# Order of waits in the load queue's group loop, and the ScalarE exponential's place in the group schedule

A Trainium2 kernel in raw Bass, reviewed for correctness before it was run.

## The reference

~~~python
import numpy as np
import jax
import jax.numpy as jnp
def _softmax(x, axis=-1):
    return jax.nn.softmax(x, axis=axis)
def _gelu(x):
    return jax.nn.gelu(x, approximate=True)
def _silu(x):
    return jax.nn.silu(x)
def _sigmoid(x):
    return jax.nn.sigmoid(x)
def _layernorm(x, axis=-1, eps=1e-05):
    m = jnp.mean(x, axis=axis, keepdims=True)
    v = jnp.var(x, axis=axis, keepdims=True)
    return (x - m) / jnp.sqrt(v + eps)
def _scatter_add(tgt, idx, src, axis=0):
    return tgt.at[idx].add(src)
def _segment_sum(src, seg, n):
    return jax.ops.segment_sum(src, seg, n)
kernel_name = 'mk_conv_preact_d1_conv_nchw64_r2_faa51e'
def setup_inputs(seed: int=0):
    np.random.seed(seed)
    _w = jnp.asarray
    def _rec_inputs():
        import jax
        import jax.numpy as jnp
        _gk = jax.random.key(seed)
        x = 7.22e-05 + 1 * jax.random.normal(jax.random.fold_in(_gk, 1), (32, 32, 32, 32), jnp.float32)
        return x
    x = _rec_inputs()
    def _L0_conv_setup():
        import jax, jax.numpy as jnp
        import numpy as np
        PS = 8
        E = 8
        def patchify(x, ps):
            B, C, h, w = x.shape
            nv, nh = (h // ps, w // ps)
            xp = jnp.pad(x, ((0, 0), (0, 0), (1, 1), (1, 1)))
            k = ps + 2
            iv = jnp.arange(nv)[:, None] * ps + jnp.arange(k)[None, :]
            ih = jnp.arange(nh)[:, None] * ps + jnp.arange(k)[None, :]
            win = xp[:, :, iv[:, None, :, None], ih[None, :, None, :]]
            return win.reshape(B * nv * nh, C, k, k)
        def unpatchify(y, h, w, ps):
            y = y[:, :, 1:-1, 1:-1]
            nv, nh = (h // ps, w // ps)
            C = y.shape[1]
            p = y.reshape(-1, C, nv * nh, ps * ps)
            B = p.shape[0]
            p = p.transpose(0, 1, 3, 2)
            p = p.reshape(B, C, ps, ps, nv, nh)
            p = p.transpose(0, 1, 4, 2, 5, 3)
            return p.reshape(B, C, h, w)
        key = jax.random.key(seed)
        k1, k2, k3 = jax.random.split(key, 3)
        C = 32
        x = jax.random.normal(k1, (32, C, 32, 32), dtype=jnp.float32)
        Wg = jax.random.normal(k2, (C, E), dtype=jnp.float32) * 0.05
        bg = jnp.zeros((E,), dtype=jnp.float32)
        Wexp = jax.random.normal(k3, (E, C, C, 3, 3), dtype=jnp.float32) * 0.05
        bexp = jnp.zeros((E, C), dtype=jnp.float32)
        return {'x': x, 'Wg': Wg, 'bg': bg, 'Wexp': Wexp, 'bexp': bexp}
    _L0_conv_all = _L0_conv_setup()
    _L0_conv_in = {k: v for k, v in _L0_conv_all.items() if k in ('Wg', 'bg', 'Wexp', 'bexp')}
    del _L0_conv_all
    return {'x': x, 'L0_conv_Wg': _L0_conv_in['Wg'], 'L0_conv_bg': _L0_conv_in['bg'], 'L0_conv_Wexp': _L0_conv_in['Wexp'], 'L0_conv_bexp': _L0_conv_in['bexp']}
def reference(x, L0_conv_Wg, L0_conv_bg, L0_conv_Wexp, L0_conv_bexp):
    import jax
    import jax.numpy as jnp
    def _L0_conv_ref(x, Wg, bg, Wexp, bexp):
        import jax, jax.numpy as jnp
        import numpy as np
        PS = 8
        E = 8
        def patchify(x, ps):
            B, C, h, w = x.shape
            nv, nh = (h // ps, w // ps)
            xp = jnp.pad(x, ((0, 0), (0, 0), (1, 1), (1, 1)))
            k = ps + 2
            iv = jnp.arange(nv)[:, None] * ps + jnp.arange(k)[None, :]
            ih = jnp.arange(nh)[:, None] * ps + jnp.arange(k)[None, :]
            win = xp[:, :, iv[:, None, :, None], ih[None, :, None, :]]
            return win.reshape(B * nv * nh, C, k, k)
        def unpatchify(y, h, w, ps):
            y = y[:, :, 1:-1, 1:-1]
            nv, nh = (h // ps, w // ps)
            C = y.shape[1]
            p = y.reshape(-1, C, nv * nh, ps * ps)
            B = p.shape[0]
            p = p.transpose(0, 1, 3, 2)
            p = p.reshape(B, C, ps, ps, nv, nh)
            p = p.transpose(0, 1, 4, 2, 5, 3)
            return p.reshape(B, C, h, w)
        B, C, H, W = x.shape
        v_pad = PS - H % PS
        h_pad = PS - W % PS
        x = jnp.pad(x, ((0, 0), (0, 0), (0, v_pad), (0, h_pad)))
        h, w = (x.shape[2], x.shape[3])
        patched = patchify(x, PS)
        feat = patched.mean(axis=(2, 3))
        logits = feat @ Wg + bg
        probs = jax.nn.softmax(logits, axis=-1)
        routing = jax.nn.one_hot(jnp.argmax(logits, axis=-1), E, dtype=probs.dtype) * probs
        def expert(w_, b_):
            y = jax.lax.conv_general_dilated(patched, w_, (1, 1), 'SAME', dimension_numbers=('NCHW', 'OIHW', 'NCHW'))
            return jax.nn.relu(y + b_[None, :, None, None])
        outs = jax.vmap(expert)(Wexp, bexp)
        combined = jnp.einsum('ne,encij->ncij', routing, outs)
        y = unpatchify(combined, h, w, PS)
        return y[:, :, :H, :W]
    def _gn(v, G=32, eps=1e-05):
        B_, C_, H_, W_ = v.shape
        g = v.reshape(B_, G, C_ // G, H_, W_)
        m = jnp.mean(g, axis=(2, 3, 4), keepdims=True)
        s = jnp.var(g, axis=(2, 3, 4), keepdims=True)
        return ((g - m) / jnp.sqrt(s + eps)).reshape(v.shape)
    def _ln_c(v, eps=1e-06):
        m = jnp.mean(v, axis=1, keepdims=True)
        s = jnp.var(v, axis=1, keepdims=True)
        return (v - m) / jnp.sqrt(s + eps)
    def _ln_t(v, eps=1e-05):
        m = jnp.mean(v, axis=-1, keepdims=True)
        s = jnp.var(v, axis=-1, keepdims=True)
        return (v - m) / jnp.sqrt(s + eps)
    def _to_tokens(v):
        B_, C_, H_, W_ = v.shape
        return v.reshape(B_, C_, H_ * W_).transpose(0, 2, 1)
    def _from_tokens(t, like):
        B_, C_, H_, W_ = like.shape
        return t.transpose(0, 2, 1).reshape(B_, C_, H_, W_)
    x = x + _L0_conv_ref(_gn(x), L0_conv_Wg, L0_conv_bg, L0_conv_Wexp, L0_conv_bexp)
    return x
_drawn_inputs = setup_inputs
def setup_inputs(seed=0):
    import zlib
    import numpy as np
    out = dict(_drawn_inputs(seed))
    spreads = {'L0_conv_bg': (0.0, 0.1), 'L0_conv_bexp': (0.0, 0.8)}
    factors = {}
    for name, (base, spread) in spreads.items():
        noise = np.random.default_rng([zlib.crc32(name.encode()), seed]).standard_normal(out[name].shape)
        drawn = base * np.exp(spread * noise) if base else spread * noise
        out[name] = jnp.asarray(drawn.astype(out[name].dtype))
    for name, factor in factors.items():
        out[name] = (out[name] * factor).astype(out[name].dtype)
    return out
~~~

## The kernel before

This version deadlocked:

~~~text
DeadlockException: Deadlock detected!
simulate(): machine quiescent with 8 timeline(s) still parked — deadlock:
  core 0 I-117: parked on SemWait { wait: SyncWait { sync_type: semaphore, id: 122, ant_name: Some("windows_ready"), wait_mode: sem_ge_reg, wait_value: None, wait_reg: Some("SP_tmp_114") }, receive_overhead_ns: 0 }
  core 0 I-1419: parked on SemWait { wait: SyncWait { sync_type: semaphore, id: 144, ant_name: Some("z_ready"), wait_mode: sem_ge_reg, wait_value: None, wait_reg: Some("PE_tmp_1416") }, receive_overhead_ns: 12 }
  core 0 I-251: parked on SemWait { wait: SyncWait { sync_type: semaphore, id: 124, ant_name: Some("sums_ready"), wait_mode: sem_ge_reg, wait_value: None, wait_reg: Some("Pool_tmp_248") }, receive_overhead_ns: 8 }
  core 0 I-3290: parked on DeviceAcquire { device: Engine { engine: DVE, component: WAIT_STAGE }, role: OTHER, parts: DeviceParts { mask: 65535, mode: 0 } }
  core 0 I-573: parked on SemWait { wait: SyncWait { sync_type: semaphore, id: 137, ant_name: Some("exp_done"), wait_mode: sem_ge_reg, wait_value: None, wait_reg: Some("DVE_tmp_556") }, receive_overhead_ns: 7 }
  core 0 I-575: parked on DeviceAcquire { device: Engine { engine: DVE, component: WAIT_STAGE }, role: OTHER, parts: DeviceParts { mask: 65535, mode: 0 } }
  core 0 I-863: parked on SemWait { wait: SyncWait { sync_type: semaphore, id: 145, ant_name: Some("blocks_done"), wait_mode: sem_ge_reg, wait_value: None, wait_reg: Some("Activation_tmp_860") }, receive_overhead_ns: 8 }
[cut]
~~~

~~~python
from contextlib import ExitStack
import concourse.bass as bass
from concourse import mybir
B, C, H, W = 32, 32, 32, 32
E, TAPS, PS = 8, 3, 8
NB = 5
NP = NB * NB
GI, GROUPS = 4, B // 4
GN = GI * NP
PIX = PS * PS
WIN = PS + 2
PITCH = NB * PS + 2
KROWS = PS * WIN
KC = TAPS * C + 1
NW = TAPS * C
WG = C // 16
PARTS = 3
LOT, LOTS = NB, NP // NB
CH = 5
CHUNKS = [(t, min(CH, NW - t)) for t in range(0, NW, CH)]
WARM_UP = 10
C_ID, C_OWN, C_PATCH, C_CODE, C_END = 0, 128, 256, 256 + NP, 384 + NP
ROUTING_AT = {4: "turn", 5: "logits", 9: "select"}
def group_order(has_next):
    chunks = [("chunk", c) for c in range(len(CHUNKS))] if has_next else []
    order = []
    for n in range(NP):
        order.append(("conv", n))
        if has_next and n in ROUTING_AT:
            order.append((ROUTING_AT[n],))
        if n > max(ROUTING_AT) and len(chunks) > 3:
            order.append(chunks.pop(0))
            if n % 5 == 4:
                order.append(chunks.pop(0))
        if n >= LOT and n % LOT == 3:
            order.append(("blocks", n // LOT - 1))
    order.append(("blocks", LOTS - 1))
    order += chunks
    return order + [("channels", 0), ("channels", 1)]
def build(nc, x, wg, bg, wexp, bexp, consts, out):
    fp32, bf16 = mybir.dt.float32, mybir.dt.bfloat16
    ALU, ACT, AX = mybir.AluOpType, mybir.ActivationFunctionType, mybir.AxisListType
    with ExitStack() as ctx:
        def sb(name, shape, dt=fp32):
            return ctx.enter_context(nc.sbuf_tensor(name, shape, dt))
        def bank(name, banks=1):
            return ctx.enter_context(nc.psum_tensor(name, [128, 512 * banks], fp32))
        def sem(name):
            return ctx.enter_context(nc.semaphore(name))
        XG = [sb(f"XG{u}", [128, GN, KROWS]) for u in range(2)]
        WS = [sb(f"WS{u}", [128, GN, NW]) for u in range(2)]
        XR = [sb(f"XR{u}", [128, GI, 256]) for u in range(2)]
        XN = sb("XN", [128, PITCH * PITCH])
        WIND = sb("WIND", [128, NP * WIN * WIN])
        Y = sb("Y", [PIX, GI, NP * C])
        Z = [sb(f"Z{i}", [128, LOT, PIX]) for i in range(2)]
        KEPT = sb("KEPT", [64, GI, 4, C * 4])
        WP = sb("WP", [128, C, TAPS, KC], bf16)
        BT = sb("BT", [128, WG])
        CONST = sb("CONST", [128, C_END])
        IDB = sb("IDB", [128, 128], bf16)
        WGT = sb("WGT", [C, E])
        BG = sb("BG", [128, E])
        STATS = sb("STATS", [128, GROUPS, 12])
        MV = sb("MV", [128, GROUPS, 2])
        VAR, ROOT, RSTD, NEWT = (sb(n, [128, GROUPS]) for n in ("VAR", "ROOT", "RSTD", "NEWT"))
        SUMS = sb("SUMS", [128, NP])
        FEAT = [sb(f"FEAT{u}", [128, C]) for u in range(2)]
        FEATT = sb("FEATT", [C, GN])
        LOGIT, LMINUS, LEXP, LCODE = (sb(n, [128, E]) for n in ("LOGIT", "LMINUS", "LEXP", "LCODE"))
        LMAX, LSUM, LPICK, PROB = (sb(n, [128, 1]) for n in ("LMAX", "LSUM", "LPICK", "PROB"))
        HOT = sb("HOT", [128, 128], bf16)
        PSEL = sb("PSEL", [128, NP])
        HOTT = sb("HOTT", [128, GN], bf16)
        PB = [sb(f"PB{u}", [128, NP]) for u in range(2)]
        XALL = WS[1][:].rearrange("p n w -> p (n w)")[:, 0:GROUPS * H * W].rearrange("p (g f) -> p g f", g=GROUPS)
        XC = WIND[:, 0:H * W]
        ident = CONST[:, C_ID:C_ID + 128]
        WROW = WG * TAPS * KC
        spare = XG[1][:].rearrange("p n k -> p (n k)")
        WR = spare[:, 0:WG * C * 9]
        W0 = spare[:, 1024:1024 + WROW]
        WPART = spare[:, 2048:2048 + PARTS * WROW // 2].bitcast(bf16).rearrange("p (t f) -> p t f", t=PARTS)
        conv_bank = [bank(f"conv_bank{i}") for i in range(2)]
        chunk_bank = [bank(f"chunk_bank{i}") for i in range(2)]
        channels_bank = [bank(f"channels_bank{i}") for i in range(2)]
        blocks_bank = bank("blocks_bank", 2)
        FIRST_BANKS = chunk_bank + conv_bank
        parts_dram = nc.dram_tensor("weight_parts", (PARTS, 128, WROW), bf16).ap()
        windows_dram = [nc.dram_tensor(f"windows{u}", (GI * C * NP, WIN * WIN), fp32).ap() for u in range(2)]
        sums_dram = [nc.dram_tensor(f"sums{u}", (GI * C, NP), fp32).ap() for u in range(2)]
        x_loaded = [sem(f"x_loaded{g}") for g in range(GROUPS)]
        xc_loaded = sem("xc_loaded")
        w_loaded, bias_loaded, small_loaded = sem("w_loaded"), sem("bias_loaded"), sem("small_loaded")
        parts_split, parts_written, wp_loaded = sem("parts_split"), sem("parts_written"), sem("wp_loaded")
        pads_set, ones_set, pool_chain = sem("pads_set"), sem("ones_set"), sem("pool_chain")
        chain = sem("chain")
        var_ready, root_ready, normalised = sem("var_ready"), sem("root_ready"), sem("normalised")
        windows_ready, windows_written = sem("windows_ready"), sem("windows_written")
        sums_ready, sums_written, feat_loaded = sem("sums_ready"), sem("sums_written"), sem("feat_loaded")
        first_sums_written, first_feat_loaded = sem("first_sums_written"), sem("first_feat_loaded")
        xg_loaded = [sem(f"xg_loaded{u}") for u in range(2)]
        residual_loaded = [sem(f"residual_loaded{u}") for u in range(2)]
        turned, feat_ready, logits_done = sem("turned"), sem("feat_ready"), sem("logits_done")
        centred, exp_done = sem("centred"), sem("exp_done")
        onehot_ready, select_done, select_copied = sem("onehot_ready"), sem("select_done"), sem("select_copied")
        chunk_done, chunk_copied = sem("chunk_done"), sem("chunk_copied")
        conv_done, z_ready = sem("conv_done"), sem("z_ready")
        blocks_done, blocks_copied = sem("blocks_done"), sem("blocks_copied")
        pool_go, pe_go, sp_go, kept_ready = sem("pool_go"), sem("pe_go"), sem("sp_go"), sem("kept_ready")
        channels_done, out_ready, out_stored = sem("channels_done"), sem("out_ready"), sem("out_stored")
        NCH = len(CHUNKS)
        x_rows = x.rearrange("(g b) c h w -> g (b c) (h w)", b=GI)
        x_rows_all = x.rearrange("b c h w -> (b c) (h w)")
        x_quarters = x.rearrange("b c (v r) w -> (c v) b (r w)", v=4)
        out_quarters = out.rearrange("b c (v r) w -> (c v) b (r w)", v=4)
        block = ctx.enter_context(nc.Block())
        @block.sync
        def _(sp):
            sp.dma_start(XALL[:, 0, :], x_rows[0]).then_inc(x_loaded[0], 16)
            sp.dma_start(WR, wexp.rearrange("e (g c) i h w -> (e g) (c i h w)", c=WG)).then_inc(w_loaded, 16)
            sp.dma_start(BT[:], bexp.rearrange("e (g c) -> (e g) c", c=WG)).then_inc(bias_loaded, 16)
            for g in range(1, 5):
                sp.dma_start(XALL[:, g, :], x_rows[g]).then_inc(x_loaded[g], 16)
            def write_windows(g, u):
                sp.wait_ge(windows_ready, g + 1)
                sp.dma_start(windows_dram[u].rearrange("(p k) w -> p (k w)", k=NP), WIND[:]
                             ).then_inc(windows_written, 16)
            def read_patches(u):
                for ky in range(TAPS):
                    sp.dma_start(XG[u][ky * C:(ky + 1) * C],
                                 windows_dram[u].rearrange("(n j) w -> j n w", j=C)[:, :, ky * WIN:ky * WIN + KROWS]
                                 ).then_inc(xg_loaded[u], 16)
            def quarters(g, u):
                sp.dma_start(XR[u][:], x_quarters[:, bass.ds(g * GI, GI), :]).then_inc(residual_loaded[u], 16)
            write_windows(0, 0)
            sp.wait_ge(windows_written, 16)
            read_patches(0)
            for g in range(5, GROUPS):
                sp.dma_start(XALL[:, g, :], x_rows[g]).then_inc(x_loaded[g], 16)
            quarters(0, 0)
            write_windows(1, 1)
            def group(g, u, has_next, has_second, i):
                if has_next:
                    sp.wait_ge(windows_written, g * 16 + 32)
                if has_second:
                    sp.wait_ge(sums_ready, g + 2)
                    sp.sem_inc(sp_go, 1)
                    sp.dma_start(XC, x_rows_all[bass.ds((g + 2) * GI * C, GI * C), :]).then_inc(xc_loaded, 16)
                if has_next:
                    read_patches(1 - u)
                    sp.wait_ge(out_stored, g * 32 + 16)
                    quarters(g + 1, 1 - u)
                if has_second:
                    write_windows(g + 2, u)
                for q in range(2):
                    sp.wait_ge(out_ready, g * 2 + q + 1)
                    sp.dma_start(out_quarters[:, bass.ds(g * GI + 2 * q, 2), :],
                                 XR[u][:, 2 * q:2 * q + 2, :]).then_inc(out_stored, 16)
            sp.sem_inc(out_stored, 16)
            with sp.Fori(0, 3) as i:
                for u in range(2):
                    group(i * 2 + u, u, True, True, i)
            group(6, 0, True, False, 3)
            group(7, 1, False, False, 3)
            sp.wait_ge(out_stored, 16 + 32 * GROUPS)
        @block.gpsimd
        def _(pool):
            steps = [0]
            def then_next(ins):
                steps[0] += 1
                ins.then_inc(pool_chain, 1)
                pool.wait_ge(pool_chain, steps[0])
            def split_weights():
                pool.wait_ge(pads_set, 1)
                pool.wait_ge(w_loaded, 16)
                raw = WR.rearrange("p (c i k x) -> p c k i x", c=WG, i=C, k=TAPS)
                w0 = W0.rearrange("p (c x m) -> p c x m", c=WG, x=TAPS)
                for kx in range(TAPS):
                    nc.gpsimd.tensor_copy(w0[:, :, kx, 0:TAPS * C].rearrange("p c (k i) -> p c k i", k=TAPS),
                                          raw[:, :, :, :, kx])
                pool.wait_ge(bias_loaded, 16)
                then_next(nc.gpsimd.tensor_copy(w0[:, :, 0, TAPS * C], BT[:]))
                then_next(nc.gpsimd.tensor_copy(WPART[:, 0, :], W0))
                then_next(nc.gpsimd.tensor_tensor(W0, W0, WPART[:, 0, :], ALU.subtract))
                then_next(nc.gpsimd.tensor_copy(WPART[:, 1, :], W0))
                then_next(nc.gpsimd.tensor_tensor(W0, W0, WPART[:, 1, :], ALU.subtract))
                nc.gpsimd.tensor_copy(WPART[:, 2, :], W0).then_inc(parts_split, 1)
            def features(g, u):
                pool.wait_ge(sums_ready, g + 1)
                pool.sem_inc(pool_go, 1)
                pool.dma_start(sums_dram[u], SUMS[:]).then_inc(sums_written, 16)
                pool.wait_ge(sums_written, g * 16)
                pool.sem_inc(pool_go, 1)
                pool.dma_start(FEAT[u][0:GN], sums_dram[u].rearrange("p k -> (p k)").rearrange("(n j) -> n j", j=C)
                               ).then_inc(feat_loaded, 16)
            def crop(g):
                done = 0
                for lot in range(LOTS):
                    pool.wait_ge(blocks_copied, g * LOTS + lot + 1)
                    pool.sem_inc(pool_go, 1)
                    whole = (lot + 1) * LOT * C // NP
                    for b in range(GI):
                        kept = nc.gpsimd.tensor_copy(
                            bass.AP(KEPT, b * 16 * C + done * 4, [[GI * 16 * C, PIX], [4 * C, 4], [1, 4 * (whole - done)]]
                                    ).rearrange("p h (c v) -> p h c v", v=4),
                            bass.AP(Y, b * NP * C + done * NP,
                                    [[GI * NP * C, PIX], [1, 4], [NP, whole - done], [NB, 4]]))
                        if lot == LOTS - 1:
                            kept.then_inc(kept_ready, 1)
                    done = whole
            split_weights()
            pool.wait_ge(parts_split, 1)
            nc.gpsimd.memset(XG[0][TAPS * C:KC], 1.0).then_inc(ones_set, 1)
            features(1, 1)
            pool.wait_ge(parts_written, 16)
            nc.gpsimd.memset(XG[1][TAPS * C:KC], 1.0).then_inc(ones_set, 1)
            with pool.Fori(0, (GROUPS - 2) // 2) as i:
                for u in range(2):
                    pool.wait_ge(feat_loaded, (i * 2 + u) * 16 + 16)
                    pool.sem_inc(pool_go, 1)
                    features(i * 2 + u + 2, u)
                    crop(i * 2 + u)
            crop(GROUPS - 2)
            crop(GROUPS - 1)
        @block.vector
        def _(dve):
            steps = [0]
            def then_next(ins):
                steps[0] += 1
                ins.then_inc(chain, 1)
                dve.wait_ge(chain, steps[0])
            def restart_chain():
                dve.sem_clear(chain)
                steps[0] = 0
            def statistics(first, end, turn):
                for g in range(first, end):
                    dve.wait_ge(x_loaded[g], 16)
                    for h in range(2):
                        last = nc.vector.bn_stats(STATS[:, g, 6 * h:6 * h + 6], XALL[:, g, 512 * h:512 * (h + 1)])
                then_next(last)
                for g in range(first, end):
                    last = nc.vector.bn_aggr(MV[:, g, :], STATS[:, g, :])
                then_next(last)
                r, t, v = (a[:, first:end] for a in (RSTD, NEWT, VAR))
                nc.vector.tensor_scalar(v, MV[:, first:end, 1], 1e-5, None, ALU.add).then_inc(var_ready, 1)
                dve.wait_ge(root_ready, turn)
                then_next(nc.vector.reciprocal(r, ROOT[:, first:end]))
                then_next(nc.vector.tensor_tensor(t, r, r, ALU.mult))
                then_next(nc.vector.tensor_tensor(t, t, v, ALU.mult))
                then_next(nc.vector.tensor_scalar(t, t, -0.5, 1.5, ALU.mult, ALU.add))
                then_next(nc.vector.tensor_tensor(r, r, t, ALU.mult))
            def normalise(g, rows):
                inside = bass.AP(XN, PITCH + 1, [[PITCH * PITCH, 128], [PITCH, H], [1, W]])
                nc.vector.tensor_scalar(inside, rows.rearrange("p (h w) -> p h w", w=W),
                                        MV[:, bass.ds(g, 1), 0], RSTD[:, bass.ds(g, 1)],
                                        ALU.subtract, ALU.mult).then_inc(normalised, 1)
                dve.wait_ge(normalised, g + 1)
            def windows(g, first, end):
                size = NB * WIN * WIN
                for vi in range(first, end):
                    last = nc.vector.tensor_copy(
                        WIND[:, vi * size:(vi + 1) * size].rearrange("p (h r s) -> p h r s", h=NB, r=WIN),
                        bass.AP(XN, vi * PS * PITCH, [[PITCH * PITCH, 128], [PS, NB], [PITCH, WIN], [1, WIN]]))
                if end == NB:
                    last.then_inc(windows_ready, 1)
            def sums(g):
                dve.wait_ge(windows_ready, g + 1)
                if isinstance(g, int) and g == 1:
                    dve.wait_ge(first_sums_written, 16)
                elif not isinstance(g, int):
                    dve.wait_ge(sums_written, (g - 1) * 16)
                nc.vector.tensor_reduce(SUMS[:], WIND[:].rearrange("p (k w) -> p k w", k=NP),
                                        AX.X, ALU.add).then_inc(sums_ready, 1)
            def turn(g):
                dve.wait_ge(turned, g + 1)
                nc.vector.tensor_copy(FEATT[:], chunk_bank[0][0:C, 0:GN]).then_inc(feat_ready, 1)
            def routing(g):
                dve.wait_ge(logits_done, g + 1)
                then_next(nc.vector.scalar_tensor_tensor(LOGIT[0:GN], chunk_bank[0][0:GN, 128:128 + E],
                                                         1.0 / (WIN * WIN), BG[0:GN], ALU.mult, ALU.add))
                then_next(nc.vector.tensor_reduce(LMAX[0:GN], LOGIT[0:GN], AX.X, ALU.max))
                nc.vector.tensor_scalar(LMINUS[0:GN], LOGIT[0:GN], LMAX[0:GN], None,
                                        ALU.subtract).then_inc(centred, 1)
                dve.wait_ge(centred, g + 1)
                then_next(nc.vector.scalar_tensor_tensor(LCODE[0:GN], LMINUS[0:GN], 0.0,
                                                         CONST[0:GN, C_CODE:C_CODE + E], ALU.is_ge, ALU.mult))
                then_next(nc.vector.tensor_reduce(LPICK[0:GN], LCODE[0:GN], AX.X, ALU.min))
                nc.vector.tensor_scalar(HOT[0:GN], CONST[0:GN, C_CODE:C_CODE + 128], LPICK[0:GN], None, ALU.is_equal)
                dve.wait_ge(exp_done, g + 1)
                then_next(nc.vector.reciprocal(PROB[0:GN], LSUM[0:GN]))
                nc.vector.tensor_scalar(PSEL[0:GN], CONST[0:GN, C_PATCH:C_PATCH + NP], PROB[0:GN], None,
                                        ALU.mult).then_inc(onehot_ready, 1)
            def selection(g, u):
                dve.wait_ge(select_done, g + 1)
                nc.vector.tensor_copy(HOTT[:], chunk_bank[1][:, 0:GN])
                nc.vector.tensor_copy(PB[u][:], chunk_bank[1][:, 128:128 + NP]).then_inc(select_copied, 1)
            def weigh(g, u, lot):
                dve.wait_ge(conv_done, g * LOTS + lot + 1)
                prob = bass.AP(PB[u], lot * LOT, [[NP, 128], [1, LOT], [0, PIX]])
                nc.vector.scalar_tensor_tensor(Z[lot % 2][:],
                                               conv_bank[lot % 2][:, 0:LOT * PIX].rearrange("p (n s) -> p n s", s=PIX),
                                               0.0, prob, ALU.max, ALU.mult).then_inc(z_ready, 1)
            def residual(g, u, q, i):
                dve.wait_ge(residual_loaded[u], 16 * (i + 1))
                dve.wait_ge(channels_done, g * 2 + q + 1)
                cells = XR[u][:, 2 * q:2 * q + 2, :].rearrange("p b (r h s) -> p (b r) h s", h=4, s=PS)
                blocks = channels_bank[q][:].rearrange("p (h r s) -> p r h s", h=4, s=PS)
                nc.vector.tensor_tensor(cells, blocks, cells, ALU.add).then_inc(out_ready, 1)
            for n, region in enumerate((W0, XN[:], HOT[:], WP[:])):
                nc.vector.memset(region, 0.0).then_inc(pads_set, 1)
            statistics(0, 1, 1)
            dve.wait_ge(pads_set, 4)
            normalise(0, XALL[:, 0, :])
            windows(0, 0, NB)
            sums(0)
            dve.wait_ge(small_loaded, 16 * 3)
            nc.vector.tensor_copy(IDB[:], ident)
            statistics(1, 2, 2)
            turn(0)
            routing(0)
            selection(0, 0)
            dve.wait_ge(windows_written, 16)
            normalise(1, XALL[:, 1, :])
            windows(1, 0, NB)
            sums(1)
            statistics(2, GROUPS, 3)
            restart_chain()
            def group(g, u, has_next, has_second, i):
                if has_next:
                    turn(g + 1)
                    routing(g + 1)
                weigh(g, u, 0)
                if has_next:
                    selection(g + 1, 1 - u)
                if has_second:
                    dve.wait_ge(xc_loaded, g * 16 + 16)
                    normalise(g + 2, XC)
                weigh(g, u, 1)
                if has_second:
                    windows(g + 2, 0, NB)
                weigh(g, u, 2)
                if has_second:
                    sums(g + 2)
                for lot in range(3, LOTS):
                    weigh(g, u, lot)
                for q in range(2):
                    residual(g, u, q, i)
                restart_chain()
            with dve.Fori(0, 3) as i:
                for u in range(2):
                    group(i * 2 + u, u, True, True, i)
            group(6, 0, True, False, 3)
            group(7, 1, False, False, 3)
        @block.scalar
        def _(act):
            def root(first, end, turn):
                act.wait_ge(var_ready, turn)
                nc.scalar.activation(ROOT[:, first:end], VAR[:, first:end], ACT.Sqrt).then_inc(root_ready, 1)
            def exponent(g):
                act.wait_ge(centred, g + 1)
                nc.scalar.activation(LEXP[0:GN], LMINUS[0:GN], ACT.Exp, accum_out=LSUM[0:GN]).then_inc(exp_done, 1)
            def chunk(g, u, c, banks=chunk_bank):
                t, n = CHUNKS[c]
                act.wait_ge(chunk_done, g * NCH + c + 1)
                nc.scalar.copy(bass.AP(WS[u], t, [[GN * NW, KC], [1, n], [NW, GN]]),
                               banks[c % len(banks)][0:KC, 0:n * GN].rearrange("p (t n) -> p t n", n=GN)
                               ).then_inc(chunk_copied, 1)
            def blocks(g, lot):
                act.wait_ge(blocks_done, g * LOTS + lot + 1)
                nc.scalar.copy(Y[:, :, lot * LOT * C:(lot + 1) * LOT * C].rearrange("p b (n c) -> p n b c", c=C),
                               blocks_bank[0:PIX, 0:LOT * 128].rearrange("p (n b c) -> p n b c", n=LOT, b=GI)
                               ).then_inc(blocks_copied, 1)
            act.dma_start(CONST[:], consts).then_inc(small_loaded, 16)
            act.dma_start(WGT[:], wg).then_inc(small_loaded, 16)
            act.dma_start(BG[:], bass.AP(bg.tensor, 0, [[0, 128], [1, E]])).then_inc(small_loaded, 16)
            root(0, 1, 1)
            act.wait_ge(parts_split, 1)
            act.dma_start(parts_dram.rearrange("t p f -> p t f"), WPART).then_inc(parts_written, 16)
            act.wait_ge(parts_written, 16)
            act.wait_ge(pads_set, 4)
            act.dma_start(WP[0:PARTS * E].rearrange("p c k m -> p (c k m)"),
                          parts_dram.rearrange("t (e g) f -> (t e) (g f)", g=16)).then_inc(wp_loaded, 16)
            act.wait_ge(sums_ready, 1)
            act.dma_start(sums_dram[0], SUMS[:]).then_inc(first_sums_written, 16)
            act.wait_ge(first_sums_written, 16)
            act.dma_start(FEAT[0][0:GN], sums_dram[0].rearrange("p k -> (p k)").rearrange("(n j) -> n j", j=C)
                          ).then_inc(first_feat_loaded, 16)
            root(1, 2, 2)
            exponent(0)
            for c in range(NCH):
                chunk(0, 0, c, FIRST_BANKS)
            root(2, GROUPS, 3)
            def group(g, u, has_next):
                for step in group_order(has_next):
                    if step[0] == "select":
                        exponent(g + 1)
                    elif step[0] == "chunk":
                        chunk(g + 1, 1 - u, step[1])
                    elif step[0] == "blocks":
                        blocks(g, step[1])
            with act.Fori(0, 3) as i:
                for u in range(2):
                    group(i * 2 + u, u, True)
            group(6, 0, True)
            group(7, 1, False)
        @block.tensor
        def _(pe):
            def turn(g, u):
                nc.tensor.transpose(chunk_bank[0][0:C, 0:GN], FEAT[u][0:GN, :], CONST[0:GN, C_ID:C_ID + GN]
                                    ).then_inc(turned, 1)
            def logits(g):
                pe.wait_ge(feat_ready, g + 1)
                nc.tensor.matmul(chunk_bank[0][0:GN, 128:128 + E], FEATT[:], WGT[:],
                                 start=True, stop=True).then_inc(logits_done, 1)
            def select(g):
                pe.wait_ge(onehot_ready, g + 1)
                nc.tensor.matmul(chunk_bank[1][:, 0:GN], HOT[0:GN, :], IDB[0:GN, 0:GN], start=True, stop=True)
                nc.tensor.matmul(chunk_bank[1][:, 128:128 + NP], CONST[0:GN, C_OWN:C_OWN + 128],
                                 PSEL[0:GN], start=True, stop=True).then_inc(select_done, 1)
            def chunk(g, c, banks=chunk_bank):
                t, n = CHUNKS[c]
                if c < len(banks):
                    pe.wait_ge(select_copied, g + 1)
                else:
                    pe.wait_ge(chunk_copied, g * NCH + c + 1 - len(banks))
                for j in range(n):
                    kx, co = divmod(t + j, C)
                    last = nc.tensor.matmul(banks[c % len(banks)][0:KC, j * GN:(j + 1) * GN],
                                            WP[:, co, kx, :], HOTT[:], start=True, stop=True)
                last.then_inc(chunk_done, 1)
            def conv(u, n):
                for kx in range(TAPS):
                    for b in range(GI):
                        patch = b * NP + n
                        o = conv_bank[n // LOT % 2][b * C:(b + 1) * C, n % LOT * PIX:(n % LOT + 1) * PIX]
                        taps = bass.AP(XG[u], patch * KROWS + kx, [[GN * KROWS, KC], [WIN, PS], [1, PS]])
                        last = nc.tensor.matmul(o, WS[u][0:KC, patch, kx * C:(kx + 1) * C], taps,
                                                start=kx == 0, stop=kx == TAPS - 1)
                return last
            def blocks(g, lot):
                pe.wait_ge(z_ready, g * LOTS + lot + 1)
                if lot:
                    pe.wait_ge(blocks_copied, g * LOTS + lot)
                pe.sem_inc(pe_go, 1)
                for j in range(LOT):
                    last = nc.tensor.transpose(blocks_bank[0:PIX, j * 128:(j + 1) * 128], Z[lot % 2][:, j, :], ident)
                last.then_inc(blocks_done, 1)
            def channels(g, q):
                for b in range(2):
                    pe.wait_ge(kept_ready, g * GI + 2 * q + b + 1)
                    pe.sem_inc(pe_go, 1)
                    for hi in range(4):
                        at = (hi * 2 + b) * PIX
                        last = nc.tensor.transpose(channels_bank[q][:, at:at + PIX], KEPT[:, 2 * q + b, hi],
                                                   CONST[0:PIX, C_ID:C_ID + PIX])
                last.then_inc(channels_done, 1)
            pe.wait_ge(small_loaded, 16 * 3)
            pe.wait_ge(first_feat_loaded, 16)
            turn(0, 0)
            logits(0)
            select(0)
            pe.wait_ge(wp_loaded, 16)
            for c in range(NCH):
                chunk(0, c, FIRST_BANKS)
            pe.wait_ge(xg_loaded[0], 16 * TAPS)
            pe.wait_ge(ones_set, 2)
            dense = WP[:].rearrange("p c k m -> p (c k m)")[:, 0:512]
            for _ in range(WARM_UP):
                nc.tensor.matmul(channels_bank[0][:], IDB[:], dense, start=True, stop=True)
            def group(g, u, has_next, i):
                pe.wait_ge(chunk_copied, (g + 1) * NCH)
                pe.wait_ge(xg_loaded[u], 16 * TAPS * (i + 1))
                for step in group_order(has_next):
                    if step[0] == "conv":
                        last = conv(u, step[1])
                        if step[1] % LOT == LOT - 1:
                            last.then_inc(conv_done, 1)
                    elif step[0] == "turn":
                        pe.wait_ge(feat_loaded, g * 16 + 16)
                        turn(g + 1, 1 - u)
                    elif step[0] == "logits":
                        logits(g + 1)
                    elif step[0] == "select":
                        select(g + 1)
                    elif step[0] == "chunk":
                        chunk(g + 1, step[1])
                    elif step[0] == "blocks":
                        blocks(g, step[1])
                    else:
                        channels(g, step[1])
            with pe.Fori(0, 3) as i:
                for u in range(2):
                    group(i * 2 + u, u, True, i)
            group(6, 0, True, 3)
            group(7, 1, False, 3)
def constants():
    import numpy as np
    c = np.zeros((128, C_END), np.float32)
    c[:, C_ID:C_ID + 128] = np.eye(128)
    for b in range(GI):
        for n in range(NP):
            c[b * NP + n, C_OWN + b * C:C_OWN + (b + 1) * C] = 1.0
            c[b * NP + n, C_PATCH + n] = 1.0
    c[:, C_CODE:C_CODE + 128] = 1.0
    for part in range(PARTS):
        c[:, C_CODE + part * E:C_CODE + (part + 1) * E] = np.arange(E) - E
    return c
def kernel(x, L0_conv_Wg, L0_conv_bg, L0_conv_Wexp, L0_conv_bexp):
    import numpy as np
    import concourse.bacc as bacc
    from concourse.bass_utils import run_bass_kernel_spmd
    nc = bacc.Bacc("TRN2", target_bir_lowering=False, num_devices=1)
    given = {"x": x, "wg": L0_conv_Wg, "bg": L0_conv_bg, "wexp": L0_conv_Wexp, "bexp": L0_conv_bexp}
    arrays = {name: np.ascontiguousarray(a) for name, a in given.items()}
    arrays["consts"] = constants()
    args = [nc.dram_tensor(name, a.shape, mybir.dt.from_np(a.dtype), kind="ExternalInput").ap()
            for name, a in arrays.items()]
    out = nc.dram_tensor("out", (B, C, H, W), mybir.dt.float32, kind="ExternalOutput").ap()
    build(nc, *args, out)
    result = run_bass_kernel_spmd(nc, [arrays], core_ids=[0])
    return result.results[0]["out"]
~~~

## The change

The kernel pipelines eight image groups: while one group is convolved, the next group's routing and weight selection are prepared and the group after that is normalised and cut into windows. The change moves ScalarE's softmax exponential to the `logits` step of the shared group order, so it comes before the first `blocks` copy that depends on it indirectly. It also makes SyncE wait for the previous window sums at the start of every group that has a successor, before it waits for the window write and issues the next loads.

~~~diff
--- before.py
+++ after.py
@@ -141,12 +141,12 @@
             quarters(0, 0)
             write_windows(1, 1)
             def group(g, u, has_next, has_second, i):
                 if has_next:
+                    sp.wait_ge(sums_ready, g + 2)
+                    sp.sem_inc(sp_go, 1)
                     sp.wait_ge(windows_written, g * 16 + 32)
                 if has_second:
-                    sp.wait_ge(sums_ready, g + 2)
-                    sp.sem_inc(sp_go, 1)
                     sp.dma_start(XC, x_rows_all[bass.ds((g + 2) * GI * C, GI * C), :]).then_inc(xc_loaded, 16)
                 if has_next:
                     read_patches(1 - u)
                     sp.wait_ge(out_stored, g * 32 + 16)
@@ -392,9 +392,9 @@
                 chunk(0, 0, c, FIRST_BANKS)
             root(2, GROUPS, 3)
             def group(g, u, has_next):
                 for step in group_order(has_next):
-                    if step[0] == "select":
+                    if step[0] == "logits":
                         exponent(g + 1)
                     elif step[0] == "chunk":
                         chunk(g + 1, 1 - u, step[1])
                     elif step[0] == "blocks":
~~~

## The check

The check is the build for the chip, then a run in the instruction-level simulator with its race detector on. The run must end, and the outputs must be finite and agree with the reference within bounds. The ways it can end:

A. it passes
B. a data race: two accesses to the same memory (SBUF, PSUM or DRAM) that nothing orders, a PSUM bank conflict among them
C. a semaphore race: a wait that different increments can meet, or an increment or clear that is not ordered with a wait and can change what the wait sees
D. deadlock or hang: instructions wait on each other for ever, whether the build finds the cycle, the simulator stops, or the run times out
E. NaN or inf turns up in an output or on the way
F. wrong values: finite, but they differ from the reference by more than the check allows
G. a read of memory that was never written or still holds another tile's data, or an access out of bounds
H. the build refuses the kernel: no space, an operand or instruction that the hardware rules do not allow, or a check of the builder such as low-precision accumulation
I. the chip stops the program with an error

## The review, before the run

**The old cycle.** `group_order` puts `("blocks", 0)` at n=8 and `("select",)` at n=9. ScalarE therefore waited for `blocks_done` before running the exponential. `blocks_done` needs `z_ready`, which comes from `weigh(g, u, 0)`. VectorE reaches that only after `routing(g + 1)`, which waits for `exp_done`. With `if step[0] == "logits": exponent(g + 1)` at n=5, the exponential is ScalarE's first action in the group. It needs only `centred`, which follows PE's logits at n=5. The cycle is cut.

**Other cycles.**
- PE at n=8 needs weigh 0. `select` at n=9 needs `onehot_ready`, issued before weigh 0.
- Chunk 0 at n=10 needs `selection`, which follows weigh 0.
- `blocks` 1 at n=13 needs weigh 1, hence `xc_loaded`. SyncE issues that load after `sums_ready >= g+2` and `windows_written >= 16g+32`. Both come from earlier work: `sums(g+1)` precedes the residual of g-1 in VectorE order.
- GpSimd waits for `sums_ready >= g+3` before cropping. PE needs GpSimd's crops only at `channels`, after every lot.

Groups 6 and 7 also close: `sums_ready` reaches 8 and `windows_written` reaches 128, exactly group 6's two waits.

**Counts.**
- `chunk_copied` is 20 per group and the group entry wait is `(g + 1) * NCH`.
- `kept_ready` is 4 per group.
- `out_stored` ends at 16+32·8 = 272, the final wait.
- `feat_loaded` reaches 112, PE's wait in group 6.
- DMAs sharing a semaphore are waited on as a total, or the next is issued only after the last was observed.
- `chain` is cleared only after its last increment was waited on.

**WIND and XC.** The XC load overwrites the start of WIND. Its readers are `sums(g+1)` and the window write of g+1. Both waits still precede the load, so swapping them loses no ordering. VectorE inherits both through `xc_loaded`.

**XG.** `read_patches(1 - u)` overwrites the buffer of group g-1. SyncE has already waited for that group's `out_ready`, which follows its `channels_done` and all its convolutions. In group 0, XG[1] holds the weight scratch. `sums_ready >= 2` follows `first_sums_written`, whose DMA ScalarE issued after `parts_written`.

**DRAM scratch.** `write_windows(g+2, u)` waits for `windows_ready >= g+3`. That follows a convolution of group g, which had waited for `xg_loaded[u]`. The sums buffer is protected by `sums_written` and `feat_loaded`.

**PSUM.** Convolution lot 2 reuses bank 0 at n=10, after `blocks` 0 waited for weigh 0. `blocks(g+1, 0)` has no `blocks_copied` wait. It is covered because PE's `channels` waited for `kept_ready`, and GpSimd's last lot waited for `blocks_copied`. The routing and chunk uses of `chunk_bank` are separated by `feat_ready`, `select_copied` and `chunk_copied`. The four interleaved accumulations write different 32-partition quadrants, so, by the Trainium skill's PSUM page, their start flags do not clear each other.

**Y, KEPT, Z, XR.** Y is rewritten only after the previous group's `channels`. KEPT is rewritten after a `blocks` transpose that follows those reads. Z[0] is read at n=8 and rewritten after n=14. XR is reloaded after `out_stored >= 32g+16`.

**Softmax scratch.** LMINUS is rewritten only after `exp_done`. LSUM is rewritten only after `centred`, which follows its earlier read.

**Layout and numerics.** The raw reshape of (channel, patch) into (patch, channel) is reproduced in `read_patches`, in FEAT and in the crop. Crop bounds 6, 12, 19, 25, 32 need 150, 300, 475, 625 and 800 elements, within 160 to 800 copied. Three bf16 parts keep the weights close to fp32. A near-tied argmax could flip, but that is unlikely.

**Space.** No allocation changes, and the earlier version already built and ran into group 0.

**Least trust.** The lines after weigh 0 have never run: the in-loop normalise, crop, `channels` and residual. Many orderings there are transitive, especially SyncE's two waits ahead of a shared DMA queue. Each was traced to a wait.

Chances: A 77%, B 7%, C 4%, D 5%, E 1%, F 3%, G 1%, H 1%, I 1%.
Forecast: A

## The result

The version passed the check.

## Why

**The exponential.** The earlier run parked VectorE on `exp_done`, ScalarE on `blocks_done` and PE on `z_ready`.

In code order, `group_order` lists `("blocks", 0)` at n=8 and `("select",)` at n=9. VectorE's `group` lists `routing(g + 1)` before `weigh(g, u, 0)`.

- ScalarE stood at `blocks(g, 0)`, with `exponent(g + 1)` after it.
- PE stood at `blocks(g, 0)`, waiting for weigh 0.
- VectorE stood inside `routing(g + 1)`, ahead of weigh 0, waiting for the exponential.

SyncE on `windows_ready` and GpSimd on `sums_ready` were waiting for VectorE work later still.

Now `if step[0] == "logits":` puts the exponential at n=5. It needs only `centred`, which needs PE's logits at n=5. In the shared list, a ScalarE step now needs PE work no later than itself, and a PE step needs ScalarE work from earlier steps. Any place after `("blocks", 0)` would close the cycle again.

The counts hold: `exponent(0)` before the loop plus groups 0 to 6 give 8 increments of `exp_done`, and `routing(7)` waits for 8.

**WIND, whose first columns are XC.** The XC load overwrites bytes that `sums(g+1)` and the window write of g+1 read. Both `sp.wait_ge(sums_ready, g + 2)` and `sp.wait_ge(windows_written, g * 16 + 32)` still stand before it. Losing the sums wait would let a load run beside a reader; this shows in group 0, since later groups have also waited for the previous group's `out_ready`, which comes after those sums.

In group 6, which now also waits for sums, the values reach 8 and 8·16 = 128, exactly what is asked. Placing the sums wait in group 7 as well would ask for 9 and hang.

**XG.** From group 1 on, `read_patches(1 - u)` is issued after SyncE has waited for the previous group's `out_ready`. That follows `channels` and every convolution of that group. Each buffer gets 4·48 = 192 increments, and the last wait is 48·4.

**PSUM.** Lot 2 writes `conv_bank[0]` from n=10. PE has by then passed `pe.wait_ge(z_ready, g * LOTS + lot + 1)` for lot 0, at n=8. Moving `blocks` 0 past n=10 would let the convolution overwrite what weigh 0 reads.

`blocks(g+1, 0)` has no `blocks_copied` wait. It relies on `channels`, whose `kept_ready` comes after GpSimd saw the fifth `blocks_copied`.

**Crop.** `whole` rounds down to 6, 12, 19, 25, 32 channels, so the first crop stays below element 150 when 160 have been copied. Rounding up to 7 would read as far as element 168, in columns of Y that ScalarE had not yet written for that group.

**What is not settled.** Both hunks passed together; each alone was not run. The stopped run explains the ScalarE hunk. It does not show that the SyncE hunk was needed. By the code, the sums wait added in group 6 is already met, since group 5's residuals come after `sums(7)`. The margin by which the values passed is not shown.

## On a chip

No run on a chip is shown. The four accumulations that share a bank rest on separate 32-partition quadrants keeping their own written-bits, which the Trainium skill's PSUM page reports as measured on trn2. Whether real engine and DMA timing, or a near-tied argmax under the chip's own rounding, changes anything is left open; nothing shown decides it.

## The review in hindsight

The forecast was right. The deciding step was "With `if step[0] == "logits": exponent(g + 1)` at n=5, the exponential is ScalarE's first action in the group." It rested on placing `blocks` 0 at n=8 and `select` at n=9 and following the wait through `routing` and weigh 0. The review then looked for a second cycle beyond the point where the earlier run had stopped, and checked group 6's two wait values as 8 and 128.

There are two small gaps. It showed that the SyncE swap "loses no ordering" but did not ask whether it adds any. Its own remark that `sums(g+1)` precedes the residual of g-1 in VectorE order shows that the wait in group 6 is already implied. The line on DMAs sharing a semaphore also gave no per-semaphore count, although the `xg_loaded` total of 192 was easy to write out.

## What to carry to other kernels

When several engines walk one shared schedule, place each wait and its producer in that list and follow the chain through engines that do not walk it: here VectorE's own order joined a later ScalarE step to an earlier PE step. When a wait is moved or given to more trips, recount the last trips, where fewer producers run. After a deadlock is cut, trace all the code behind the old stopping point, since that run says nothing about it.
